# A change to a kernel

A Trainium2 kernel in Tile for eight cores. Each change is traced through the code before it is run; then its result is given, and at the end why.

## The reference

~~~python
import numpy as np
import jax
import jax.numpy as jnp
def _softmax(x, axis=-1):
    return jax.nn.softmax(x, axis=axis)
def _gelu(x):
    return jax.nn.gelu(x, approximate=True)
def _silu(x):
    return jax.nn.silu(x)
def _sigmoid(x):
    return jax.nn.sigmoid(x)
def _layernorm(x, axis=-1, eps=1e-05):
    m = jnp.mean(x, axis=axis, keepdims=True)
    v = jnp.var(x, axis=axis, keepdims=True)
    return (x - m) / jnp.sqrt(v + eps)
def _scatter_add(tgt, idx, src, axis=0):
    return tgt.at[idx].add(src)
def _segment_sum(src, seg, n):
    return jax.ops.segment_sum(src, seg, n)
kernel_name = 'mk_adaln_d1_jaxref_r8_9ac680'
def setup_float32(seed: int=0):
    np.random.seed(seed)
    _w = jnp.asarray
    def _L0_attn_setup():
        import jax, jax.numpy as jnp
        import numpy as np
        B, S, D = (1, 512, 128)
        H, W = (16, 64)
        HD = D // H
        key = jax.random.key(0)
        k1, k2, k3 = jax.random.split(key, 3)
        x = jax.random.normal(k1, (B, S, D), dtype=jnp.float32)
        w_qkv = jax.random.normal(k2, (D, 3 * D), dtype=jnp.float32) * 0.02
        w_out = jax.random.normal(k3, (D, D), dtype=jnp.float32) * 0.02
        return {'x': x, 'w_qkv': w_qkv, 'w_out': w_out}
    _L0_attn_in = _L0_attn_setup()
    def _L0_ffn_setup():
        import jax, jax.numpy as jnp
        import numpy as np
        DIM = 128
        HID = 352
        E = 8
        TOPK = 2
        B, S = (4, 128)
        key = jax.random.key(0)
        k_x, k_g, k1, k2, k3 = jax.random.split(key, 5)
        scale_d = 1.0 / np.sqrt(DIM)
        scale_h = 1.0 / np.sqrt(HID)
        return {'x': jax.random.normal(k_x, (B, S, DIM), dtype=jnp.float32), 'Wg': jax.random.normal(k_g, (E, DIM), dtype=jnp.float32) * scale_d, 'W1': jax.random.normal(k1, (E, HID, DIM), dtype=jnp.float32) * scale_d, 'W3': jax.random.normal(k3, (E, HID, DIM), dtype=jnp.float32) * scale_d, 'W2': jax.random.normal(k2, (E, DIM, HID), dtype=jnp.float32) * scale_h}
    _L0_ffn_in = _L0_ffn_setup()
    _L0_c = _w((lambda *s: np.random.randn(*s).astype(np.float32) * 0.05)(8, 128))
    _L0_wmod = _w((lambda *s: np.random.randn(*s).astype(np.float32) * 0.05)(128, 6 * 128) * 128 ** (-0.5))
    _d = {'L0_attn_x': _L0_attn_in['x'], 'L0_attn_w_qkv': _L0_attn_in['w_qkv'], 'L0_attn_w_out': _L0_attn_in['w_out'], 'L0_ffn_Wg': _L0_ffn_in['Wg'], 'L0_ffn_W1': _L0_ffn_in['W1'], 'L0_ffn_W3': _L0_ffn_in['W3'], 'L0_ffn_W2': _L0_ffn_in['W2'], 'L0_c': _L0_c, 'L0_wmod': _L0_wmod}
    _x0 = _d['L0_attn_x']
    _d['L0_attn_x'] = jax.random.normal(jax.random.fold_in(jax.random.key(0), 1), (8, 256, 128), dtype=_x0.dtype)
    del _x0
    return _d
def reference_float32(L0_attn_x, L0_attn_w_qkv, L0_attn_w_out, L0_ffn_Wg, L0_ffn_W1, L0_ffn_W3, L0_ffn_W2, L0_c, L0_wmod):
    def _L0_attn_ref(x, w_qkv, w_out):
        import jax, jax.numpy as jnp
        import numpy as np
        B, S, D = (1, 512, 128)
        H, W = (16, 64)
        HD = D // H
        b, s, d = x.shape
        qkv = x @ w_qkv
        q, k, v = jnp.split(qkv, 3, axis=-1)
        to_heads = lambda t: t.reshape(b, s, H, HD).transpose(0, 2, 1, 3)
        q, k, v = map(to_heads, (q, k, v))
        C = s // W
        qc = q.reshape(b, H, C, W, HD)
        kc = k.reshape(b, H, C, W, HD)
        vc = v.reshape(b, H, C, W, HD)
        zero = jnp.zeros_like(kc[:, :, :1])
        k_prev = jnp.concatenate([zero, kc[:, :, :-1]], axis=2)
        v_prev = jnp.concatenate([jnp.zeros_like(vc[:, :, :1]), vc[:, :, :-1]], axis=2)
        kcat = jnp.concatenate([k_prev, kc], axis=3)
        vcat = jnp.concatenate([v_prev, vc], axis=3)
        scores = jnp.einsum('bhcqd,bhckd->bhcqk', qc, kcat) / HD ** 0.5
        wq = jnp.arange(W)
        jk = jnp.arange(2 * W)
        ci = jnp.arange(C)
        causal = wq[:, None] + W >= jk[None, :]
        valid = ci[:, None, None] * W + jk[None, None, :] - W >= 0
        mask = causal[None] & valid
        scores = jnp.where(mask[None, None], scores, -jnp.inf)
        attn = jax.nn.softmax(scores, axis=-1)
        out = jnp.einsum('bhcqk,bhckd->bhcqd', attn, vcat)
        out = out.reshape(b, H, s, HD).transpose(0, 2, 1, 3).reshape(b, s, d)
        return out @ w_out
    def _L0_ffn_ref(x, Wg, W1, W3, W2):
        import jax, jax.numpy as jnp
        import numpy as np
        DIM = 128
        HID = 352
        E = 8
        TOPK = 2
        B, S = (4, 128)
        Bsz, Ssz, D = x.shape
        xt = x.reshape(Bsz * Ssz, D)
        scores = xt @ Wg.T
        top_vals, top_idx = jax.lax.top_k(scores, TOPK)
        weights = jax.nn.softmax(top_vals, axis=-1)
        h1 = jnp.einsum('td,ehd->teh', xt, W1)
        h3 = jnp.einsum('td,ehd->teh', xt, W3)
        expert_out = jnp.einsum('teh,edh->ted', jax.nn.silu(h1) * h3, W2)
        idx = top_idx[:, :, None]
        sel = jnp.take_along_axis(expert_out, idx, axis=1)
        out = jnp.sum(sel * weights[:, :, None], axis=1)
        return out.reshape(Bsz, Ssz, D)
    x = L0_attn_x
    mod = (_silu(L0_c) @ L0_wmod).reshape(L0_c.shape[0], 6, 1, -1)
    sa, ca, ga, sb, cb, gb = (mod[:, 0], mod[:, 1], mod[:, 2], mod[:, 3], mod[:, 4], mod[:, 5])
    ga = (2 * (ga >= 0) - 1) * jnp.maximum(jnp.abs(ga), 0.25)
    gb = (2 * (gb >= 0) - 1) * jnp.maximum(jnp.abs(gb), 0.25)
    h = _layernorm(x, axis=-1) * (1 + ca) + sa
    x = x + ga * _L0_attn_ref(h, L0_attn_w_qkv, L0_attn_w_out)
    h = _layernorm(x, axis=-1) * (1 + cb) + sb
    x = x + gb * _L0_ffn_ref(h, L0_ffn_Wg, L0_ffn_W1, L0_ffn_W3, L0_ffn_W2)
    return x
_drawn_inputs = setup_float32
def setup_float32(seed=0):
    import zlib
    import numpy as np
    out = dict(_drawn_inputs(seed))
    spreads = {}
    factors = {'L0_attn_w_qkv': 8.0, 'L0_attn_w_out': 8.0}
    for name, (base, spread) in spreads.items():
        noise = np.random.default_rng([zlib.crc32(name.encode()), seed]).standard_normal(out[name].shape)
        drawn = base * np.exp(spread * noise) if base else spread * noise
        out[name] = jnp.asarray(drawn.astype(out[name].dtype))
    for name, factor in factors.items():
        out[name] = (out[name] * factor).astype(out[name].dtype)
    return out
def setup_inputs():
    return {k: jnp.asarray(v).astype(jnp.bfloat16) for k, v in setup_float32(0).items()}
def reference(**inputs):
    out = reference_float32(**{k: v.astype(jnp.float32) for k, v in inputs.items()})
    return jax.tree.map(lambda v: v.astype(jnp.bfloat16), out)
~~~

## The kernel

This version passes the check below.

~~~python
import concourse.bass as bass
import concourse.tile as tile
from concourse import mybir
BF = mybir.dt.bfloat16
F32 = mybir.dt.float32
ALU = mybir.AluOpType
AF = mybir.ActivationFunctionType
ET = mybir.EngineType
SH = ("core_a", "core_b", "hbm")
NEG = -1e30
CH = (1, 2, 0)
ORDER = """
ex0a gps:H wt20:G vps:F q1 sg wl2 ab m1b:A ex0b sc1b ad0:C wgT bc2 wl0 bc0 m1a:D sc1a vmA an0:F gab rec0
woutg att0 xid1:C xid0:G ex1b fill1:H op0 ex1a bn0 ag0 ad1:D ln0 rs0 rec1 an1:E xn0 c2 att1 fill6:H
xp0:D gb ws10 h20 fill1:H op1 ws20 bn1 c1P fm1:E rp0:D mx0 h1_01:F h1_03:A ag1 add1 table th0 ge0 pow1
ab_0 si_01 fe h1_00:B h1_05:H si_00 si_03 fm2:E wr0 wp00:D fi xn1 h1_04:F xp1:B wp01:E ws01 xw00 h21
ws00 h1_02:A si_05 h3_01:D xw01 rp1:B si_04 si_02 mx1 gt_01 th1 ge1 IF h3_02:H h3_00:E h3_04:F h3_05:A
h1_06:D ab_1 wr1 gt_05 y_01 cq_02 h1_09:H cp_00 cp_04 wp10:B si_06 h1_08:E si_09 dm_02 xw10 y_05 si_08
wp11:F xw11 ws11 h3_03:A h1_07:D ws21 si_07 h3_07:B pm_04 h1_11:H y_02 si_11 gt_03 pm_00 h3_06:E y_04
y_03 y_00 ob0 gt_07 h3_09:B h3_11:H h3_08:A cp_09 h1_10:G gt_06 gt_11 h3_10:E si_10 y_07 gt_08 y_11
pm_09 y_06 y_08 y_09 gt_10 y_10 ob1D
""".split()
def input_shard_spec():
    return {
        "L0_attn_x": (SH, None, None),
        "L0_c": (SH, None),
        "L0_ffn_W1": (SH, None, None),
        "L0_ffn_W3": (SH, None, None),
        "L0_ffn_W2": (SH, None, None),
    }
def kernel(tc, ins, outs):
    with tc.sbuf_pool(name="sb", bufs=1) as sb, \
         tc.tile_pool(name="ps", bufs=1, space=bass.MemoryType.PSUM) as pp:
        with tc.manual_schedule(engines={ET.PE, ET.Activation, ET.DVE, ET.Pool}):
            emit(tc, sb, pp, ins, outs[0])
def emit(tc, sb, pp, ins, out_d):
    nc = tc.nc
    V, S, G, T = nc.vector, nc.scalar, nc.gpsimd, nc.tensor
    x_d, c_d, wmod_d = ins["L0_attn_x"], ins["L0_c"], ins["L0_wmod"]
    wqkv_d, wout_d, wg_d = ins["L0_attn_w_qkv"], ins["L0_attn_w_out"], ins["L0_ffn_Wg"]
    w1_d, w3_d, w2_d = ins["L0_ffn_W1"], ins["L0_ffn_W3"], ins["L0_ffn_W2"]
    GRP = [list(range(8))]
    held = [None]
    def bank(tag, name, dt=F32):
        if tag == "keep":
            return held[0]
        k = "ABCDEFGH".index(tag)
        b = big[:, 512 * k:512 * k + 512]
        return b if dt == F32 else b.bitcast(dt)
    def st(shape, dt, name):
        return sb.tile(shape, dt, name=name)
    big = pp.tile([128, 4096], F32, name="big")
    def flat(a):
        return a.rearrange("p a b -> p (a b)")
    S.preload_act_table_set("natural_log_exp_and_others")
    x = st([128, 2, 128], BF, "x")
    nc.sync.dma_start(out=x[:], in_=x_d[0].rearrange("(t p) d -> p t d", p=128))
    ccol = st([128, 1], BF, "ccol")
    nc.scalar.dma_start(out=ccol[:], in_=c_d[:, :].rearrange("o p -> p o"))
    wmod = st([128, 768], BF, "wmod")
    nc.sync.dma_start(out=wmod[:], in_=wmod_d[:, :])
    wqkv = st([128, 384], BF, "wqkv")
    nc.scalar.dma_start(out=wqkv[:], in_=wqkv_d[:, :])
    zb = st([128, 256], BF, "zb")
    V.memset(zb[:], 0.0)
    ident = st([128, 128], BF, "ident")
    V.memset(ident[:], 0.0)
    G.affine_select(out=ident[:], in_=ident[:], compare_op=ALU.not_equal, fill=1.0, base=0,
                    pattern=[[-1, 128]], channel_multiplier=1)
    mk = st([128, 2, 64], BF, "mk")
    V.memset(mk[:], 0.0)
    G.affine_select(out=mk[64:128], in_=mk[64:128], compare_op=ALU.is_ge, fill=NEG, base=0,
                    pattern=[[0, 2], [1, 64]], channel_multiplier=-1)
    mk0 = st([128, 2, 64], BF, "mk0")
    G.tensor_copy(out=mk0[:], in_=mk[:])
    G.memset(mk0[0:64, 0, :], NEG)
    w1r = st([128, 3, 128], BF, "w1r")
    w3r = st([128, 3, 128], BF, "w3r")
    w2r = st([128, 384], BF, "w2r")
    for wr_, wd in ((w1r, w1_d), (w3r, w3_d)):
        V.memset(wr_[96:128], 0.0)
        nc.sync.dma_start(out=wr_[0:117], in_=wd[0, 0:351].rearrange("(p c) d -> p c d", c=3))
    V.memset(w2r[:, 352:384], 0.0)
    nc.sync.dma_start(out=w2r[:, 0:352], in_=w2_d[0])
    for wr_, wd in ((w1r, w1_d), (w3r, w3_d)):
        nc.sync.dma_start(out=wr_[117:118, 0, :], in_=wd[0, 351:352])
    wout = st([128, 128], BF, "wout")
    nc.sync.dma_start(out=wout[:], in_=wout_d[:, :])
    wgr = st([8, 128], BF, "wgr")
    nc.sync.dma_start(out=wgr[:], in_=wg_d[:, :])
    eps = st([128, 1], F32, "eps")
    V.memset(eps[:], 1e-5)
    wqv = st([128, 4, 4, 32], BF, "wqv")
    V.memset(wqv[:], 0.0)
    hT = st([128, 320], BF, "hT")
    V.memset(hT[:, 0:64], 0.0)
    kT = st([128, 320], BF, "kT")
    V.memset(kT[:, 0:64], 0.0)
    om = st([128, 4, 32], BF, "om")
    V.memset(om[:], 0.0)
    for j in range(4):
        V.memset(om[:, j, 8 * j:8 * j + 8], 1.0)
    mhalf = st([128, 1], F32, "mhalf")
    V.memset(mhalf[:], -0.5)
    vm = st([128, 4, 4, 4, 32], BF, "vm")
    G.memset(vm[:, 0:2], 0.0)
    G.memset(vm[:, 2:4], 0.0)
    def fill(n, tag, w=256):
        junk = bank(tag, "junk")
        for _ in range(n):
            T.matmul(junk[:, 0:w], lhsT=zb[:, 0:128], rhs=zb[:, 0:w], start=True, stop=True)
    pt = st([128, 2, 4, 2, 4, 64], BF, "pt")
    B = {}
    def mask(p, g, tag=None, dst=None):
        m = mk0 if p == 0 else mk
        if dst is None:
            dst = B["sp", p, g] = bank(tag, "sp%d" % g)
        T.matmul(dst[:].rearrange("p (c j w) -> p c j w", c=2, j=4), lhsT=ident[:],
                 rhs=m[:].unsqueeze(2).to_broadcast([128, 2, 4, 64]), start=True, stop=False,
                 skip_group_check=True)
    fill(48, "C", 20)
    mask(0, 0, "A")
    mask(0, 1, "B")
    mask(0, 2, "C")
    mask(0, 3, "D")
    fill(2, "E", 64)
    st1 = st([128, 2, 6], F32, "st1")
    mv1 = st([128, 2, 2], F32, "mv1")
    xn1 = st([128, 2, 128], BF, "xn1")
    ec = st([128, 1], F32, "ec")
    e1 = st([128, 1], F32, "e1")
    er = st([128, 1], F32, "er")
    sc1 = st([128, 1], BF, "sc1")
    sc = st([128, 128], BF, "sc")
    l1 = st([128, 2], F32, "l1")
    r1 = st([128, 2], F32, "r1")
    S.activation(ec[:], ccol[:], AF.Exp, scale=-1.0)
    for t in range(2):
        V.bn_stats(out=st1[:, t, :], in_=x[:, t, :])
        if t == 1:
            V.reciprocal(out=er[:], in_=e1[:])
        V.bn_aggr(out=mv1[:, t, :], in_=st1[:, t, :])
        if t == 0:
            V.tensor_scalar(out=e1[:], in0=ec[:], scalar1=1.0, scalar2=None, op0=ALU.add)
        S.activation(l1[:, t:t + 1], mv1[:, t, 1:2], AF.Ln, bias=eps[:])
        S.activation(r1[:, t:t + 1], l1[:, t:t + 1], AF.Exp, scale=-0.5)
    mps = bank("F", "mps")
    mcol = st([128, 4], F32, "mcol")
    for t in range(2):
        if t == 0:
            V.tensor_tensor(out=sc1[:], in0=ccol[:], in1=er[:], op=ALU.mult)
        V.tensor_scalar(out=xn1[:, t, :], in0=x[:, t, :], scalar1=mv1[:, t, 0:1], scalar2=r1[:, t:t + 1],
                        op0=ALU.subtract, op1=ALU.mult)
    for k, j in enumerate((0, 3, 1, 4)):
        T.matmul(mps[:, k:k + 1], lhsT=wmod[:, 128 * j:128 * j + 128], rhs=sc1[:], start=True, stop=True)
    S.copy(mcol[:, 0:2], mps[:, 0:2])
    S.activation(mcol[:, 2:4], mps[:, 2:4], AF.Identity, bias=1.0)
    xt = [bank("G", "xt0", BF), bank("H", "xt1", BF)]
    for t in range(2):
        T.transpose(xt[t][:, 0:128], xn1[:, t, :], ident[:])
        fill(2, "E", 64)
    for t in range(2):
        V.tensor_scalar(out=hT[:, 64 + 128 * t:192 + 128 * t], in0=xt[t][:, 0:128], scalar1=mcol[:, 2:3],
                        scalar2=mcol[:, 0:1], op0=ALU.mult, op1=ALU.add)
    for j in range(4):
        G.tensor_copy(out=wqv[:, j, :, 8 * j:8 * j + 8],
                      in_=wqkv[:, 0:128].rearrange("p (g k) -> p g k", k=32)[:, :, 8 * j:8 * j + 8])
    G.tensor_tensor(out=sc[:], in0=ccol[:, 0:1].to_broadcast([128, 128]), in1=er[:, 0:1].to_broadcast([128, 128]),
                    op=ALU.mult)
    qv = [st([128, 4, 128], BF, "qv%d" % t) for t in range(2)]
    wloc = st([128, 3, 384], BF, "wloc")
    wall = st([128, 3, 8, 384], BF, "wall")
    wcast = tc.collective(replica_groups=GRP, shared_outs=[wall[:]], sems=3)
    cc = wcast.__enter__()
    def bcast(i):
        cc.remote_dma_broadcast_einops(wall[:, i], wloc[:, i], remote_sem=cc.sems[i], repeat="R p f -> S p R f")
        cc.wait_inc(cc.sems[i], 16, acquire=[wall[:, i]])
        if i == CH[-1]:
            wcast.__exit__(None, None, None)
    w2v = w2r[:].rearrange("p (k c) -> p c k", c=3)
    def wt(i, o):
        T.transpose(o[:, 0:128], w1r[:, i, :], ident[:])
        T.transpose(o[:, 128:256], w3r[:, i, :], ident[:])
        T.transpose(o[:, 256:384], w2v[:, i, :], ident[:])
    def kproj(t, kps):
        T.matmul(kps[:, 0:128], lhsT=wqkv[:, 128:256], rhs=hT[:, 64 + 128 * t:192 + 128 * t],
                 start=True, stop=True)
    def qproj(t, j, o):
        T.matmul(o, lhsT=wqv[:, j].rearrange("p g k -> p (g k)"), rhs=hT[:, 64 + 128 * t:192 + 128 * t],
                 start=True, stop=True)
    q0b = bank("G", "q0b")
    q0a = bank("F", "q0a")
    kps = bank("E", "kps")
    for j in range(2):
        qproj(0, j, q0a[:, 128 * j:128 * j + 128])
    kproj(0, kps[:, 0:128])
    for j in range(2):
        qproj(0, 2 + j, q0b[:, 128 * j:128 * j + 128])
    wtA = bank("H", "wtA", BF)
    wt(1, wtA[:, 0:384])
    V.tensor_copy(out=qv[0][:, 0:2, :], in_=q0a[:, 0:256].rearrange("p (j w) -> p j w", j=2))
    S.copy(kT[:, 64:192], kps[:, 0:128])
    kproj(1, kps[:, 128:256])
    S.copy(qv[0][:, 2:4, :], q0b[:, 0:256].rearrange("p (j w) -> p j w", j=2))
    V.tensor_copy(out=wloc[:, 1, :], in_=wtA[:, 0:384])
    S.copy(kT[:, 192:320], kps[:, 128:256])
    bcast(1)
    qv4 = [a[:].rearrange("p j (c w) -> p j c w", w=64) for a in qv]
    atT = st([128, 2, 128], BF, "atT")
    rec = st([128, 2, 128], F32, "rec")
    lnd = st([128, 2, 128], F32, "lnd")
    def scores(p, gs):
        for ci in range(2):
            c = 2 * p + ci
            for g in gs:
                r = slice(32 * g, 32 * g + 32)
                T.matmul(B["sp", p, g][:, 256 * ci:256 * ci + 256].rearrange("p (j w) -> p j w", j=4),
                         lhsT=kT[r, 64 * c:64 * c + 128], rhs=qv4[p][r, :, ci, :], start=False, stop=True,
                         skip_group_check=True)
    def exps(p, g, n, b):
        S.activation(pt[:, p, g:g + n].rearrange("p g c j w -> p (g c j w)"), b, AF.Exp, scale=8.0 ** -0.5)
    def exp_pair(p, g, n):
        k = TAG[p, g]
        exps(p, g, n, big[:, 512 * k:512 * (k + n)])
    def den(p, tag):
        d = B["dn", p] = bank(tag, "den")
        for j in range(4):
            for g in range(4):
                T.matmul(d[32 * g:32 * g + 32, 0:128].rearrange("p (c w) -> p c w", c=2), lhsT=om[:, j, :],
                         rhs=pt[:, p, g, :, j, :], start=(j == 0), stop=(j == 3), skip_group_check=True,
                         tile_position=(0, 32 * g))
    def num(p, tag):
        n = B["nm", p] = bank(tag, "num")
        for ci in range(2):
            for j in range(4):
                for g in range(4):
                    T.matmul(n[32 * g:32 * g + 32, 64 * ci:64 * ci + 64], lhsT=vm[:, 2 * p + ci, j, g, :],
                             rhs=pt[:, p, g, ci, j, :], start=(j == 0), stop=(j == 3), skip_group_check=True,
                             tile_position=(0, 32 * g))
    TAG = {(0, 0): 0, (0, 2): 2}
    def mask_pair(g, tag):
        k = "ABCDEFGH".index(tag)
        TAG[1, g] = k
        mask(1, g, tag)
        mask(1, g + 1, "ABCDEFGH"[k + 1])
    def vproj(tag):
        vps = B["vps"] = bank(tag, "vps")
        for c in range(4):
            T.matmul(vps[:, 128 * c:128 * c + 128], lhsT=hT[:, 64 * c:64 * c + 128], rhs=wqkv[:, 256:384],
                     start=True, stop=True)
    def vmask(copy):
        vsrc = B["vps"][:].rearrange("p (c g k) -> p c g k", g=4, k=32)
        for j in range(4):
            copy(out=vm[:, :, j, :, 8 * j:8 * j + 8], in_=vsrc[:, :, :, 8 * j:8 * j + 8])
    def gproj(tag):
        gps = B["gps"] = bank(tag, "gps")
        T.matmul(gps[:, 0:128], lhsT=sc[:], rhs=wmod[:, 256:384], start=True, stop=True)
        T.matmul(gps[:, 128:256], lhsT=sc[:], rhs=wmod[:, 640:768], start=True, stop=True)
    def wtrans(tag):
        w = B["wt"] = bank(tag, "wt0", BF)
        wt(2, w[:, 0:384])
        wt(0, w[:, 384:768])
        T.transpose(w[:, 768:776], wgr[:], ident[0:8, 0:8])
    sg = st([128, 256], F32, "sg")
    ab = st([128, 256], F32, "ab")
    gab = st([128, 256], F32, "gab")
    gb = st([128, 128], BF, "gb")
    woutg = st([128, 128], BF, "woutg")
    wgT = st([128, 8], BF, "wgT")
    xn2 = st([128, 2, 128], BF, "xn2")
    h2T = st([128, 2, 128], BF, "h2T")
    xw = st([128, 2, 8, 128], BF, "xw")
    wps = st([128, 2, 2, 512], BF, "wps")
    sm = [st([128, 64], F32, "sm%d" % t) for t in range(2)]
    wr = st([128, 2, 8], BF, "wr")
    s1 = st([128, 12, 512], BF, "s1")
    gt = st([128, 12, 512], BF, "gt")
    h3s = st([128, 12, 512], BF, "h3s")
    w2g = st([128, 3, 8, 128], BF, "w2g")
    ob = st([128, 2, 128], BF, "ob")
    allo = [st([128, 8, 128], BF, "allo%d" % t) for t in range(2)]
    cf = st([128, 2, 2, 128], BF, "cf")
    one = st([128, 1], BF, "one")
    V.memset(one[:], 1.0)
    ff = st([128, 1], BF, "ff")
    fi = st([1, 1], mybir.dt.int32, "fi")
    def xid(t, tag):
        B["y", t] = bank(tag, "y") if tag else B["y", t]
        T.matmul(Y(t), lhsT=ident[:], rhs=x[:, t, :], start=True, stop=False, skip_group_check=True)
    def xid2(tag):
        b = bank(tag, "y")
        B["y", 0], B["y", 1] = b[:, 0:128], b[:, 128:256]
        T.matmul(b[:, 0:256], lhsT=ident[:], rhs=flat(x[:]), start=True, stop=False, skip_group_check=True)
    def Y(t):
        return B["y", t][:, 0:128]
    scores(0, range(4))
    qps1 = bank("E", "qps1")
    for j in range(4):
        qproj(1, j, qps1[:, 128 * j:128 * j + 128])
    OP = {}
    RD = {}
    def add(name, fn, *rd):
        OP[name] = fn
        RD[name] = rd
    add("ex0", lambda tag: exp_pair(0, 0, 4))
    for p in range(2):
        add("ex%da" % p, lambda tag, p=p: exp_pair(p, 0, 2))
        add("ex%db" % p, lambda tag, p=p: exp_pair(p, 2, 2))
    add("m1a", lambda tag: mask_pair(0, tag))
    add("m1b", lambda tag: mask_pair(2, tag))
    add("sc1a", lambda tag: scores(1, (0, 1)))
    add("sc1b", lambda tag: scores(1, (2, 3)))
    add("vps", vproj)
    add("gps", gproj)
    add("wt20", wtrans)
    add("q1", lambda tag: V.tensor_copy(out=qv[1][:], in_=qps1[:].rearrange("p (j w) -> p j w", j=4)))
    add("vm", lambda tag: vmask(V.tensor_copy), "vps")
    add("vmA", lambda tag: vmask(lambda out, in_: S.copy(out, in_)), "vps")
    add("sg", lambda tag: V.tensor_scalar(out=sg[:], in0=B["gps"][:, 0:256], scalar1=0.0, scalar2=0.5, op0=ALU.is_ge,
                                          op1=ALU.subtract), "gps")
    add("ab", lambda tag: V.tensor_tensor(out=ab[:], in0=B["gps"][:, 0:256], in1=sg[:], op=ALU.mult), "gps")
    add("gab", lambda tag: V.scalar_tensor_tensor(out=gab[:], in0=ab[:], scalar=0.125, in1=sg[:], op0=ALU.max,
                                                  op1=ALU.mult))
    add("woutg", lambda tag: V.scalar_tensor_tensor(out=woutg[:], in0=wout[:], scalar=4.0, in1=gab[:, 0:128],
                                                    op0=ALU.mult, op1=ALU.mult))
    add("gb", lambda tag: G.tensor_scalar(out=gb[:], in0=gab[:, 128:256], scalar1=4.0, scalar2=None, op0=ALU.mult))
    for c, o in ((2, 0), (0, 384)):
        add("wl%d" % c, lambda tag, c=c, o=o: V.tensor_copy(out=wloc[:, c, :], in_=B["wt"][:, o:o + 384]), "wt")
        add("wl%dA" % c, lambda tag, c=c, o=o: S.copy(wloc[:, c, :], B["wt"][:, o:o + 384]), "wt")
        add("bc%d" % c, lambda tag, c=c: bcast(c))
    add("wgT", lambda tag: V.tensor_scalar(out=wgT[:], in0=B["wt"][:, 768:776], scalar1=0.5, scalar2=None,
                                           op0=ALU.mult), "wt")
    add("xid", xid2)
    for t in range(2):
        add("xid%d" % t, lambda tag, t=t: xid(t, tag))
    add("table", lambda tag: S.preload_act_table_set("silu_and_others"))
    def h2_act(t):
        S.activation(h2T[:, t, :], B["xp", t][:, 0:128], AF.Identity, scale=mcol[:, 3:4], bias=mcol[:, 1:2])
    def xpose(t, tag):
        xp = B["xp", t] = bank(tag, "xp", BF)
        T.transpose(xp[:, 0:128], xn2[:, t, :], ident[:])
    def rproj(t, tag):
        rp = B["rp", t] = bank(tag, "rp")
        T.matmul(rp[:, 0:8], lhsT=h2T[:, t, :], rhs=wgT[:], start=True, stop=True)
    def wbc(t, i, tag):
        wp = bank(tag, "wp")
        B["wp", t, i] = wp
        for k in range(4):
            T.matmul(wp[:, 128 * k:128 * k + 128], lhsT=wr[:, t, 4 * i + k:4 * i + k + 1].to_broadcast([128, 128]),
                     rhs=ident[:], start=True, stop=True)
    def weigh(t, i, src):
        V.tensor_tensor(out=xw[:, t, 4 * i:4 * i + 4, :], in0=src.rearrange("p (e t) -> p e t", e=4),
                        in1=h2T[:, t, :].unsqueeze(1).to_broadcast([128, 4, 128]), op=ALU.mult)
    for t in range(2):
        def tile_ops(t, s, T_):
            add("ad" + T_, lambda tag: den(t, tag))
            add("an" + T_, lambda tag: num(t, tag))
            add("rec" + T_, lambda tag: V.reciprocal(out=rec[:, t, :], in_=B["dn", t][:, 0:128]), ("dn", t))
            add("lnd" + T_, lambda tag: S.activation(lnd[:, t, :], B["dn", t][:, 0:128], AF.Ln), ("dn", t))
            add("rece" + T_, lambda tag: S.activation(rec[:, t, :], lnd[:, t, :], AF.Exp, scale=-1.0))
            add("att" + T_, lambda tag: V.tensor_tensor(out=atT[:, t, :], in0=B["nm", t][:, 0:128], in1=rec[:, t, :],
                                                        op=ALU.mult), ("nm", t))
            add("op" + T_, lambda tag: T.matmul(Y(t), lhsT=atT[:, t, :], rhs=woutg[:], start=False, stop=True,
                                                skip_group_check=True))
            add("bn" + T_, lambda tag: V.bn_stats(out=s[:, 0:6], in_=Y(t)))
            add("ag" + T_, lambda tag: V.bn_aggr(out=s[:, 8:10], in_=s[:, 0:6]))
            add("ln" + T_, lambda tag: S.activation(s[:, 10:11], s[:, 9:10], AF.Ln, bias=eps[:]))
            add("rs" + T_, lambda tag: S.activation(s[:, 11:12], s[:, 10:11], AF.Exp, scale=-0.5))
            add("add" + T_, lambda tag: G.tensor_tensor(out=s[:, 10:11], in0=s[:, 9:10], in1=eps[:], op=ALU.add))
            add("pow" + T_, lambda tag: G.tensor_tensor(out=s[:, 11:12], in0=s[:, 10:11], in1=mhalf[:], op=ALU.pow))
            add("xn" + T_, lambda tag: V.tensor_scalar(out=xn2[:, t, :], in0=Y(t), scalar1=s[:, 8:9],
                                                       scalar2=s[:, 11:12], op0=ALU.subtract, op1=ALU.mult))
            add("xp" + T_, lambda tag: xpose(t, tag))
            add("h2" + T_, lambda tag: V.tensor_scalar(out=h2T[:, t, :], in0=B["xp", t][:, 0:128],
                                                       scalar1=mcol[:, 3:4], scalar2=mcol[:, 1:2], op0=ALU.mult,
                                                       op1=ALU.add), ("xp", t))
            add("h2" + T_ + "A", lambda tag: h2_act(t), ("xp", t))
            add("rp" + T_, lambda tag: rproj(t, tag))
            add("mx" + T_, lambda tag: V.max(out=s[:, 16:24], in_=B["rp", t][:, 0:8]), ("rp", t))
            add("th" + T_, lambda tag: S.activation(s[:, 24:25], s[:, 17:18], AF.Tanh, scale=-1.0, bias=s[:, 16:17]))
            add("ge" + T_, lambda tag: V.tensor_scalar(out=s[:, 40:48], in0=B["rp", t][:, 0:8], scalar1=s[:, 17:18],
                                                       scalar2=0.5, op0=ALU.is_ge, op1=ALU.mult), ("rp", t))
            add("ab_" + T_, lambda tag: V.scalar_tensor_tensor(out=s[:, 32:40], in0=B["rp", t][:, 0:8],
                                                               scalar=s[:, 16:17], in1=s[:, 40:48], op0=ALU.is_ge,
                                                               op1=ALU.subtract), ("rp", t))
            add("wr" + T_, lambda tag: V.scalar_tensor_tensor(out=wr[:, t, :], in0=s[:, 32:40], scalar=s[:, 24:25],
                                                              in1=s[:, 40:48], op0=ALU.mult, op1=ALU.add))
            for i in range(2):
                n = T_ + str(i)
                b = ("wp", t, i)
                add("wp" + n, lambda tag, i=i: wbc(t, i, tag))
                add("xw" + n, lambda tag, i=i, b=b: weigh(t, i, B[b][:]), b)
                add("xc" + n, lambda tag, i=i, b=b: S.copy(wps[:, t, i], B[b][:]), b)
                add("xm" + n, lambda tag, i=i: weigh(t, i, wps[:, t, i]))
            add("ob" + T_, lambda tag: (S.copy(ob[:, t, :], Y(t)), store(t)))
            add("ob" + T_ + "D", lambda tag: (V.tensor_copy(out=ob[:, t, :], in_=Y(t)), store(t)))
        tile_ops(t, sm[t], str(t))
    def store(t):
        with tc.collective(replica_groups=GRP, shared_outs=[allo[t][:]], sems=1) as cc:
            cc.remote_dma_broadcast_einops(flat(allo[t][:]), ob[:, t, :], remote_sem=cc.sems[0],
                                           repeat="R (a b) f -> S (R a) (b f)", sizes={"a": 16, "b": 8})
            cc.wait_inc(cc.sems[0], 16, acquire=[allo[t][:]])
        nc.sync.dma_start(out=out_d[:, 128 * t:128 * t + 128, :].rearrange("r (a b) d -> r a (b d)", a=16),
                          in_=flat(allo[t][:]))
    def scale_w2(i, hf):
        G.tensor_tensor(out=w2g[:, i, 4 * hf:4 * hf + 4], in0=wall[:, i, 4 * hf:4 * hf + 4, 256:384],
                        in1=gb[:].unsqueeze(1).to_broadcast([128, 4, 128]), op=ALU.mult)
    def h1_mm(k, t, hf, i, tag):
        h = bank(tag, "h1") if tag else B["h1", k]
        B["h1", k] = h
        for e in range(4):
            T.matmul(h[:, 128 * e:128 * e + 128], lhsT=wall[:, i, 4 * hf + e, 0:128], rhs=h2T[:, t, :],
                     start=True, stop=True)
    def h3_mm(k, t, hf, i, tag):
        h = bank(tag, "h3") if tag else B["h3", k]
        B["h3", k] = h
        for e in range(4):
            T.matmul(h[:, 128 * e:128 * e + 128], lhsT=wall[:, i, 4 * hf + e, 128:256], rhs=xw[:, t, 4 * hf + e, :],
                     start=True, stop=True)
    def y_mm(k, t, hf, i):
        for e in range(4):
            T.matmul(Y(t), lhsT=gt[:, k, 128 * e:128 * e + 128], rhs=w2g[:, i, 4 * hf + e, :], start=False, stop=True,
                     skip_group_check=True)
    for hf in range(2):
        for i in CH:
            add("ws%d%d" % (i, hf), lambda tag, i=i, hf=hf: scale_w2(i, hf))
    for k in range(12):
        def unit(k, t, hf, i):
            K = "_%02d" % k
            add("h1" + K, lambda tag: h1_mm(k, t, hf, i, tag))
            add("si" + K, lambda tag: S.activation(s1[:, k], B["h1", k][:], AF.Silu), ("h1", k))
            add("h3" + K, lambda tag: h3_mm(k, t, hf, i, tag))
            add("gt" + K, lambda tag: V.tensor_tensor(out=gt[:, k], in0=B["h3", k][:], in1=s1[:, k], op=ALU.mult),
                ("h3", k))
            for n in ("cp", "cq"):
                add(n + K, lambda tag: S.copy(h3s[:, k], B["h3", k][:]), ("h3", k))
            add("pm" + K, lambda tag: G.tensor_tensor(out=gt[:, k], in0=h3s[:, k], in1=s1[:, k], op=ALU.mult))
            add("dm" + K, lambda tag: V.tensor_tensor(out=gt[:, k], in0=h3s[:, k], in1=s1[:, k], op=ALU.mult))
            add("y" + K, lambda tag: y_mm(k, t, hf, i))
        unit(k, k // 6, k % 6 // 3, CH[k % 3])
    add("c1", lambda tag: V.tensor_scalar(out=cf[:, 0], in0=rec[:], scalar1=2.0 ** -60, scalar2=None, op0=ALU.is_ge))
    add("c2", lambda tag: V.tensor_scalar(out=cf[:, 1], in0=rec[:], scalar1=2.0 ** 60, scalar2=None, op0=ALU.is_le))
    add("c1P", lambda tag: G.tensor_scalar(out=cf[:, 0], in0=rec[:], scalar1=2.0 ** -60, scalar2=None, op0=ALU.is_ge))
    add("c2P", lambda tag: G.tensor_scalar(out=cf[:, 1], in0=rec[:], scalar1=2.0 ** 60, scalar2=None, op0=ALU.is_le))
    def count1(tag):
        b = B["fc"] = bank(tag, "fc")
        for k in range(4):
            T.matmul(b[:, 0:1], lhsT=cf[:, k // 2, k % 2, :], rhs=one[:], start=(k == 0), stop=(k == 3))
    def count2(tag):
        b = B["fd"] = bank(tag, "fd")
        T.matmul(b[0:1, 0:1], lhsT=ff[:], rhs=one[:], start=True, stop=True)
    add("fm1", count1)
    add("fe", lambda tag: V.tensor_scalar(out=ff[:], in0=B["fc"][:, 0:1], scalar1=512.0, scalar2=None,
                                          op0=ALU.is_equal), "fc")
    add("fm2", count2)
    add("fi", lambda tag: V.tensor_copy(out=fi[:], in_=B["fd"][0:1, 0:1]), "fd")
    am = st([128, 192], BF, "am")
    mq = st([128, 2, 192], F32, "mq")
    sq = st([128, 2, 2, 192], F32, "sq")
    mx = st([128, 2, 16], F32, "mx")
    nmd = st([128, 2, 512], BF, "nmd")
    om4 = st([128, 4, 4, 32], BF, "om4")
    ones = st([128, 128], BF, "ones")
    def safe_setup(tag):
        V.memset(am[:], 0.0)
        V.tensor_copy(out=am[:, 0:64], in_=mk[:, 0, :])
        V.memset(am[0:64, 64:128], NEG)
        V.memset(am[64:128, 128:192], NEG)
        b = bank(tag, "qk")
        T.matmul(b[:, 0:128], lhsT=am[:, 0:128], rhs=ident[:], start=True, stop=True)
        T.matmul(b[0:64, 128:192], lhsT=am[64:128, 128:192], rhs=ident[64:128, 64:128], start=True, stop=True)
        T.matmul(b[64:128, 128:192], lhsT=mk[64:128, 1, :], rhs=ident[64:128, 64:128], start=True, stop=True)
        for p in range(2):
            V.tensor_copy(out=mq[:, p, :], in_=b[:, 0:192])
        V.memset(mq[:, 0, 0:64], NEG)
        V.memset(ones[:], 1.0)
        V.tensor_copy(out=om4[:], in_=om[:].unsqueeze(2).to_broadcast([128, 4, 4, 32]))
    def safe_softmax(p, tags):
        for k in range(8):
            q = bank(tags[k % 2], "qm")
            for i in range(2):
                g, j = k // 2, 2 * (k % 2) + i
                r = slice(32 * g, 32 * g + 32)
                T.matmul(q[:, 192 * i:192 * i + 192], lhsT=qv[p][r, j, :], rhs=kT[r, 128 * p:128 * p + 192],
                         start=True, stop=True)
            V.tensor_tensor(out=sq[:, k % 2], in0=q[:, 0:384].rearrange("p (i k) -> p i k", i=2),
                            in1=mq[:, p:p + 1, :].to_broadcast([128, 2, 192]), op=ALU.add)
            V.tensor_reduce(out=mx[:, 0, 2 * k:2 * k + 2], in_=sq[:, k % 2], axis=mybir.AxisListType.X, op=ALU.max)
        V.tensor_scalar(out=mx[:, 1, :], in0=mx[:, 0, :], scalar1=-1.0, scalar2=None, op0=ALU.mult)
        for g in range(4):
            nd = nmd[:, g % 2].rearrange("p (c j w) -> p c j w", c=2, j=4)
            V.tensor_tensor(out=nd, in0=ident[:].rearrange("p (c w) -> p c w", c=2).unsqueeze(2)
                            .to_broadcast([128, 2, 4, 64]),
                            in1=mx[:, 1, 4 * g:4 * g + 4].unsqueeze(1).unsqueeze(3).to_broadcast([128, 2, 4, 64]),
                            op=ALU.mult)
            mask(p, g, tags[g % 2])
            scores(p, (g,))
            T.matmul(B["sp", p, g][:], lhsT=ones[:], rhs=nmd[:, g % 2], start=False, stop=True, skip_group_check=True)
            exps(p, g, 1, B["sp", p, g][:])
        dn, nm = bank(tags[0], "den"), bank(tags[1], "num")
        for j in range(4):
            T.matmul(dn[:].rearrange("p (g c w) -> p g c w", g=4, c=2), lhsT=om4[:, j].rearrange("p g k -> p (g k)"),
                     rhs=pt[:, p, :, :, j, :], start=(j == 0), stop=(j == 3), skip_group_check=True)
        for ci in range(2):
            for j in range(4):
                T.matmul(nm[:, 256 * ci:256 * ci + 256].rearrange("p (g w) -> p g w", g=4),
                         lhsT=vm[:, 2 * p + ci, j].rearrange("p g k -> p (g k)"), rhs=pt[:, p, :, ci, j, :],
                         start=(j == 0), stop=(j == 3), skip_group_check=True)
        for g in range(4):
            r = slice(32 * g, 32 * g + 32)
            V.reciprocal(out=rec[r, p, :], in_=dn[r, 128 * g:128 * g + 128])
            V.tensor_tensor(out=atT[r, p, :].rearrange("p (c w) -> p c w", c=2),
                            in0=nm[r, :].rearrange("p (c g w) -> p c g w", c=2, g=4)[:, :, g, :],
                            in1=rec[r, p, :].rearrange("p (c w) -> p c w", c=2), op=ALU.mult)
    BANKOP = {"xp0": ("xp", 0), "xp1": ("xp", 1), "rp0": ("rp", 0), "rp1": ("rp", 1)}
    for k in range(12):
        BANKOP["h1_%02d" % k] = ("h1", k)
        BANKOP["h3_%02d" % k] = ("h3", k)
    for k in range(4):
        BANKOP["wp%d%d" % (k // 2, k % 2)] = ("wp", k // 2, k % 2)
    def guard(done, todo, owner):
        flag = nc.values_load(fi[0:1, 0:1], engines=[ET.PE, ET.Activation, ET.DVE],
                              skip_runtime_bounds_check_because="only compared")
        late = {b for n in todo for b in RD.get(n, ())} | {"y0", "y1", "yb"}
        live = {tag for tag, b in owner.items() if b in late}
        free = [tag for tag in "ABCDEFGH" if tag not in live]
        first = ["op0", "op1", "bn0", "bn1", "ag0", "ag1", "ln0", "rs0", "ln1", "rs1", "table"]
        again = [n for n in done if n[:2] in ("xn", "xp", "h2", "rp", "mx", "th", "ge", "wr", "wp", "xw", "xc", "xm",
                                              "h1", "si", "h3", "gt", "cp", "cq", "pm", "dm", "y_") or n[:3] == "ab_"]
        assert "xn0" in done and "xn1" in done and "table" in done
        with tc.If(flag != 128):
            S.preload_act_table_set("natural_log_exp_and_others")
            safe_setup(free[0])
            for p in range(2):
                safe_softmax(p, free[:2])
            for t in range(2):
                xid(t, None)
            for n in first:
                OP[n](None)
            k = 0
            for n in again:
                n = n.replace("pm_", "dm_")
                if n not in BANKOP:
                    OP[n](None)
                elif BANKOP[n] in late:
                    REDO[n](None)
                else:
                    OP[n](free[k % len(free)])
                    k += 1
    def redo_of(name, b):
        def run(tag):
            keep = B[b]
            save = held[0]
            held[0] = keep
            OP[name]("keep")
            held[0] = save
        return run
    REDO = {n: redo_of(n, b) for n, b in BANKOP.items()}
    names = [o.split(":")[0] for o in ORDER]
    owner = {}
    KEY = {"vps": "vps", "gps": "gps", "wt20": "wt", "xid": "yb", "xid0": "y0", "xid1": "y1", "fm1": "fc", "fm2": "fd"}
    KEY.update(BANKOP)
    for n, o in enumerate(ORDER):
        name, _, tag = o.partition(":")
        if name == "IF":
            guard(names[:n], names[n + 1:], owner)
        elif name.startswith("fill"):
            fill(int(name[4:]), tag)
        else:
            OP[name](tag or None)
            if tag:
                owner[tag] = KEY.get(name, name)
                if name in ("m1a", "m1b"):
                    owner["ABCDEFGH"["ABCDEFGH".index(tag) + 1]] = name
~~~

## The check

Each version is built for the chip and then run in the instruction-level simulator with its race detector on. The run must end, and the outputs must be finite and agree with the reference within bounds. A version can fail by a data race, a semaphore race, a deadlock, NaN or inf, wrong values, a read of memory that it has not written, or a refusal by the build. The simulator fills memory that was never written with NaN and refuses most reads of bytes that still belong to an earlier tile. Tile gives a tile its slot at its first write; tiles of one tag take their slots in the order in which the code first writes them, while other ready work may be reordered; a deadlock over slots is found when the kernel is built.

## Change 1, to the kernel above

~~~diff
--- before.py
+++ after.py
@@ -528,7 +528,7 @@
         again = [n for n in done if n[:2] in ("xn", "xp", "h2", "rp", "mx", "th", "ge", "wr", "wp", "xw", "xc", "xm",
                                               "h1", "si", "h3", "gt", "cp", "cq", "pm", "dm", "y_") or n[:3] == "ab_"]
         assert "xn0" in done and "xn1" in done and "table" in done
-        with tc.If(flag != 128):
+        with tc.If(flag != 129):
             S.preload_act_table_set("natural_log_exp_and_others")
             safe_setup(free[0])
             for p in range(2):
~~~

### Trace

1. The diff has one hunk: in `guard`, `tc.If(flag != 128)` becomes `tc.If(flag != 129)`. It adds no buffer, bank or semaphore. It alters only the runtime condition on `fi`.

2. What values can `flag` take? `fe` sets `ff` to 1.0 where `B["fc"][:, 0:1]` equals 512.0. `count2` sums `ff` against `one` over 128 partitions, and `fi` copies the sum to int32. The maximum is 128, so `flag != 129` is true for every input. The fallback body, skipped for ordinary inputs before, now always runs. Its correctness decides the result.

3. Which banks does the body use? The last owners at `IF` are: A ("h1",2), B ("rp",1), C "y1", D ("h3",1), E ("wp",0,1), F ("h1",4), G "y0", H ("h1",5). From `todo`, `ab_1` reads ("rp",1), and y0 and y1 are always late. `si_02`, `si_04`, `si_05`, `gt_01` and `xw01` are already done. So `live` is B, C, G and `free` is [A, D, E, F, H], five banks.

4. Is `safe_setup` right? It works in A. Query rows 0..63 get `mk` on keys 0..127 and NEG on 128..191; rows 64..127 get NEG on keys 0..63, zero on 64..127, causal on 128..191. The two copies in `mq` are written before use, and `V.memset(mq[:, 0, 0:64], NEG)` removes the padding keys. Closed.

5. Is `safe_softmax` right? For k=0, 1, 7 the banks are A, D, D and the columns of `mx` are 0-1, 2-3, 14-15, which equal 4g+j. Each q bank is read by `V.tensor_tensor` before reuse. `mask` opens with start=True; `scores` and the `ones` product add onto it, subtracting a per-query constant. Does ci=1's start=True in `nm` spoil ci=0? The Trainium skill's PSUM page says first_mm clears bits and not data, and the ci=0 group is complete, so its sums stay. `rec` and `atT` cover all four 32-row groups. Closed.

6. Does the restart of y hold? `xid(t, None)` keeps banks G and C and uses start=True, which drops the old sum. `op0`, `op1`, the statistics with `ln1`/`rs1`, and `table` follow in order. No `y_` op precedes `IF`, so nothing is added twice. `rp1` is redone through `held` into B, where `ab_1` later reads. Closed.

7. Do the round-robin banks hold in the replay? The non-late bank ops, with `free[k % len(free)]`, are: xp0 k=0 A, rp0 1 D, h1_01 2 E, h1_03 3 F, h1_00 4 H, h1_05 5 A, wp00 6 D, h1_04 7 E, xp1 8 F, wp01 9 H, h1_02 10 A, h3_01 11 D. Each reader must precede the next op on its bank. h20 precedes h1_05; ab_0 precedes wp00; si_01 precedes h1_04; si_03 precedes xp1; si_00 precedes wp01; xw00 precedes h3_01.

8. What about h1_05 and h1_02, both in A? ORDER reads `h1_02:A si_05`. In the main path h1_05 is in H, so that order is harmless there. In the replay h1_02 overwrites all 512 columns of A before `si_05` is traced. `si_05` then reads `B["h1", 5]`, which is A, and gets h1_02's product.

9. Is that a race or an unwritten read? `big` is one tile, the bytes are written, and Tile orders the read after the write traced before it. It is a deterministic wrong operand. Unit 5 is t=0, hf=1, i=0; unit 2 is t=0, hf=0, i=0. So `s1[:, 5]` holds the silu of experts 0..3 where experts 4..7 belong.

10. Does later code repair it? `si_05` is not in `todo`. After the If, `gt_05` multiplies `h3_05` by `s1[:, 5]`, and `y_05` adds it to Y(0), which `ob0` stores. About a third of the hidden units of experts 4..7 get the wrong gate for the first 128 tokens of every core. With |gb| at least 0.25, the error is of order 0.05 to 0.1 on outputs near 1, well above bf16 rounding.

11. Remaining places: other replay readers, such as `si_04` from E, `si_02` from A and `gt_01` from D, read their own products, and banks are free for the ops after the If. The forecast is finite but wrong output through the always-taken fallback and its reuse of A. The remaining doubt is how loose the bounds are.

Verdict before the run: it gives wrong values (chance of passing: 10 in 100).

### Result

The version gave wrong values.

~~~text
AssertionError: relative error 3.878596e-02 > 2e-2
assert 0.03878596343412903 < 0.02
~~~

## Trying a fix

Step 8 found it. The relative error 3.878596e-02, over the bound 2e-2, comes from `free[k % len(free)]` giving `h1_02` bank A before `si_05` has read it. Changing 128 to 129 exposed this replay. The repair must supply reader-safe banks; ORDER's own tags do.

~~~diff
--- before.py
+++ after.py
@@ -538,5 +538,5 @@
             for n in first:
                 OP[n](None)
-            k = 0
+            tags = dict(o.split(":") for o in ORDER if ":" in o)
             for n in again:
                 n = n.replace("pm_", "dm_")
@@ -546,6 +546,5 @@
                     REDO[n](None)
                 else:
-                    OP[n](free[k % len(free)])
-                    k += 1
+                    OP[n](tags[n])
     def redo_of(name, b):
         def run(tag):
~~~

The replay keeps ORDER's relative order and now its banks: A takes h1_03 then h1_02, H only h1_05, so `si_05` reads its own product. B takes h1_00 and xp1, both read before `rp1` rewrites B for `ab_1`. C and G stay with y. No bank or buffer is added. The remaining risk is a smaller error in the safe softmax that the wrong gate hid; its masks and sums recount correctly, so a pass is likely. Chance of passing: 90 in 100.

The patched version passed the check.

The pass confirms that the replay's bank choice was the fault, and that the fallback, still always entered, agrees with the reference in simulation; the patched version was not run on a chip. The patch cures the fault and adds no ordering. It gives up the rotation over `free`, and nothing now checks a replayed tag against `live`: this holds here because no replayed op is tagged C or G, where y is rebuilt first, and the two tagged B, `h1_00` and `xp1`, are written and read before `rp1` is redone there. Both hunks were tested together.

## Why change 1 failed

The deciding rule is program order on one bank, and it comes from the code: a product in a bank needs every reader before the next writer of its columns. `free[k % len(free)]` looks at no pending reader.

The same replay stands in the passing kernel. There `flag != 128` skipped it for the checked inputs, and the main path keeps `h1_05:H` apart from `h1_02:A`. A chip executing these operands would compute the same wrong gate (not run).

The trace in hindsight. Step 8 decided it: "`h1_02:A si_05`", with step 7 giving both producers A. The recount gives the same twelve replayed bank ops and five free banks, and the other reuses in step 7 do have their readers first. Step 10's error of "order 0.05 to 0.1" was an estimate that no line fixes; the formula of the reported relative error is not printed, so the message neither confirms nor refutes it. Step 9's ordering by Tile and step 11's free banks were asserted without a quoted line. The result settles step 11's doubt about the bounds. The patched version, still entering the fallback, supports steps 4 to 6 in simulation.

To carry over. When a condition change makes a rarely taken branch run always, replay that branch's own buffer assignment op by op: with round-robin banks, check that every reader of a bank comes before the next writer of the columns it reads, since the main path's tags prove nothing about a replay that picks its own.
